# Output staging through a two-slot SBUF buffer, earlier x reloads, and a reordered TensorE schedule in the attention phase

A Trainium2 kernel in raw Bass, reviewed for correctness before it was run.

## The reference

~~~python
import numpy as np
import jax
import jax.numpy as jnp
def _softmax(x, axis=-1):
    return jax.nn.softmax(x, axis=axis)
def _gelu(x):
    return jax.nn.gelu(x, approximate=True)
def _silu(x):
    return jax.nn.silu(x)
def _sigmoid(x):
    return jax.nn.sigmoid(x)
def _layernorm(x, axis=-1, eps=1e-05):
    m = jnp.mean(x, axis=axis, keepdims=True)
    v = jnp.var(x, axis=axis, keepdims=True)
    return (x - m) / jnp.sqrt(v + eps)
def _scatter_add(tgt, idx, src, axis=0):
    return tgt.at[idx].add(src)
def _segment_sum(src, seg, n):
    return jax.ops.segment_sum(src, seg, n)
kernel_name = 'mk_xattn_seq_d1_seqx_r2_659d9c'
def setup_inputs(seed: int=0):
    np.random.seed(seed)
    _w = jnp.asarray
    def _rec_inputs():
        import jax
        import jax.numpy as jnp
        _rk = jax.random.key(seed)
        x = -0.000296 + 1 * jax.random.normal(jax.random.fold_in(_rk, 1), (4, 2048, 640), jnp.float32)
        _lenS = 2048 - jax.random.randint(jax.random.fold_in(_rk, 7), (4,), 0, max(1, 2048 // 4) + 1, jnp.int32)
        _lenS2 = 128 - jax.random.randint(jax.random.fold_in(_rk, 8), (4,), 0, max(1, 128 // 4) + 1, jnp.int32)
        _ctx_2048P = jax.random.normal(jax.random.fold_in(_rk, 11), (4, 16, 1024), jnp.float32)
        _ctx_2048c = jax.random.dirichlet(jax.random.fold_in(_rk, 511), 0.3 * jnp.ones((16,), jnp.float32), (4, 128))
        _ctx_2048t = jnp.einsum('bsk,bkd->bsd', _ctx_2048c, _ctx_2048P)
        _ctx_2048t = _ctx_2048t * jax.lax.rsqrt(jnp.mean(jnp.square(_ctx_2048t)) + 1e-12) * 0.953939
        ctx_2048 = 0.00118529 + 0.99962 * (_ctx_2048t + 0.3 * jax.random.normal(jax.random.fold_in(_rk, 611), (4, 128, 1024), jnp.float32))
        fside_Bx4x4_0 = jax.random.uniform(jax.random.fold_in(_rk, 12), (4, 4, 4), jnp.float32, 0.0, 0.981965)
        return (x, ctx_2048, fside_Bx4x4_0)
    x, ctx_2048, fside_Bx4x4_0 = _rec_inputs()
    def _L0_xattn_setup():
        import jax, jax.numpy as jnp
        import numpy as np
        HEADS = 20
        NUM_IP_TOKENS = 4
        NUM_DUMMY_TOKENS = 4
        IP_SCALE = 1.0
        ASPECT_RATIO = 1.0
        NEG = -10000.0
        def _grid_hw(seq_len, aspect_ratio):
            width = int((seq_len / aspect_ratio) ** 0.5)
            height = seq_len // width
            while width * height != seq_len:
                if width * height < seq_len:
                    width += 1
                else:
                    width -= 1
                height = seq_len // width
            return (height, width)
        def _sdpa(q, k, v, mask=None):
            dh = q.shape[-1]
            scores = jnp.einsum('bhqd,bhkd->bhqk', q, k) / jnp.sqrt(jnp.asarray(dh, q.dtype))
            if mask is not None:
                scores = scores + mask
            probs = jax.nn.softmax(scores, axis=-1)
            return jnp.einsum('bhqk,bhkd->bhqd', probs, v)
        def _split_heads(x, heads):
            b, l, d = x.shape
            return x.reshape(b, l, heads, d // heads).transpose(0, 2, 1, 3)
        def _merge_heads(x):
            b, h, l, dh = x.shape
            return x.transpose(0, 2, 1, 3).reshape(b, l, h * dh)
        def _ip_mask(bbox, batch_size, seq_len, dtype):
            M = bbox.shape[1]
            height, width = _grid_hw(seq_len, ASPECT_RATIO)
            x = jnp.linspace(0.0, 1.0, width, dtype=dtype)
            y = jnp.linspace(0.0, 1.0, height, dtype=dtype)
            yg, xg = jnp.meshgrid(y, x, indexing='ij')
            xg = xg.reshape(-1)
            yg = yg.reshape(-1)
            x1, y1, x2, y2 = (bbox[..., 0:1], bbox[..., 1:2], bbox[..., 2:3], bbox[..., 3:4])
            inside = (xg >= x1) & (xg <= x2) & (yg >= y1) & (yg <= y2)
            ip_mask = jnp.where(inside, 0.0, NEG).astype(dtype)
            ip_mask = jnp.transpose(ip_mask, (0, 2, 1))[:, None]
            ip_mask = jnp.repeat(ip_mask, NUM_IP_TOKENS // M, axis=-1)
            dummy = jnp.where(jnp.any(inside, axis=1), NEG, 0.0).astype(dtype)
            dummy = jnp.repeat(dummy[:, None, :, None], NUM_DUMMY_TOKENS, axis=-1)
            return jnp.concatenate([dummy, ip_mask], axis=-1)
        key = jax.random.key(seed)
        ks = jax.random.split(key, 12)
        B, S, D, C = (4, 2048, 640, 1024)
        text_len, M = (77, 4)
        hidden_states = jax.random.normal(ks[0], (B, S, D), jnp.float32)
        encoder_hidden_states = jax.random.normal(ks[1], (B, text_len + NUM_IP_TOKENS + NUM_DUMMY_TOKENS, C), jnp.float32)
        p1 = jax.random.uniform(ks[2], (B, M, 2), jnp.float32)
        p2 = jax.random.uniform(ks[3], (B, M, 2), jnp.float32)
        bbox = jnp.concatenate([jnp.minimum(p1, p2), jnp.maximum(p1, p2)], axis=-1)
        s = 0.02
        w_q = jax.random.normal(ks[4], (D, D), jnp.float32) * s
        w_k = jax.random.normal(ks[5], (C, D), jnp.float32) * s
        w_v = jax.random.normal(ks[6], (C, D), jnp.float32) * s
        w_k_ip = jax.random.normal(ks[7], (C, D), jnp.float32) * s
        w_v_ip = jax.random.normal(ks[8], (C, D), jnp.float32) * s
        w_out = jax.random.normal(ks[9], (D, D), jnp.float32) * s
        b_out = jnp.zeros((D,), jnp.float32)
        return {'hidden_states': hidden_states, 'encoder_hidden_states': encoder_hidden_states, 'bbox': bbox, 'w_q': w_q, 'w_k': w_k, 'w_v': w_v, 'w_k_ip': w_k_ip, 'w_v_ip': w_v_ip, 'w_out': w_out, 'b_out': b_out}
    _L0_xattn_all = _L0_xattn_setup()
    _L0_xattn_in = {k: v for k, v in _L0_xattn_all.items() if k in ('w_q', 'w_k', 'w_v', 'w_k_ip', 'w_v_ip', 'w_out', 'b_out')}
    del _L0_xattn_all
    return {'x': x, 'ctx_2048': ctx_2048, 'fside_Bx4x4_0': fside_Bx4x4_0, 'L0_xattn_w_q': _L0_xattn_in['w_q'], 'L0_xattn_w_k': _L0_xattn_in['w_k'], 'L0_xattn_w_v': _L0_xattn_in['w_v'], 'L0_xattn_w_k_ip': _L0_xattn_in['w_k_ip'], 'L0_xattn_w_v_ip': _L0_xattn_in['w_v_ip'], 'L0_xattn_w_out': _L0_xattn_in['w_out'], 'L0_xattn_b_out': _L0_xattn_in['b_out']}
def reference(x, ctx_2048, fside_Bx4x4_0, L0_xattn_w_q, L0_xattn_w_k, L0_xattn_w_v, L0_xattn_w_k_ip, L0_xattn_w_v_ip, L0_xattn_w_out, L0_xattn_b_out):
    import jax
    import jax.numpy as jnp
    def _L0_xattn_ref(hidden_states, encoder_hidden_states, bbox, w_q, w_k, w_v, w_k_ip, w_v_ip, w_out, b_out):
        import jax, jax.numpy as jnp
        import numpy as np
        HEADS = 20
        NUM_IP_TOKENS = 4
        NUM_DUMMY_TOKENS = 4
        IP_SCALE = 1.0
        ASPECT_RATIO = 1.0
        NEG = -10000.0
        def _grid_hw(seq_len, aspect_ratio):
            width = int((seq_len / aspect_ratio) ** 0.5)
            height = seq_len // width
            while width * height != seq_len:
                if width * height < seq_len:
                    width += 1
                else:
                    width -= 1
                height = seq_len // width
            return (height, width)
        def _sdpa(q, k, v, mask=None):
            dh = q.shape[-1]
            scores = jnp.einsum('bhqd,bhkd->bhqk', q, k) / jnp.sqrt(jnp.asarray(dh, q.dtype))
            if mask is not None:
                scores = scores + mask
            probs = jax.nn.softmax(scores, axis=-1)
            return jnp.einsum('bhqk,bhkd->bhqd', probs, v)
        def _split_heads(x, heads):
            b, l, d = x.shape
            return x.reshape(b, l, heads, d // heads).transpose(0, 2, 1, 3)
        def _merge_heads(x):
            b, h, l, dh = x.shape
            return x.transpose(0, 2, 1, 3).reshape(b, l, h * dh)
        def _ip_mask(bbox, batch_size, seq_len, dtype):
            M = bbox.shape[1]
            height, width = _grid_hw(seq_len, ASPECT_RATIO)
            x = jnp.linspace(0.0, 1.0, width, dtype=dtype)
            y = jnp.linspace(0.0, 1.0, height, dtype=dtype)
            yg, xg = jnp.meshgrid(y, x, indexing='ij')
            xg = xg.reshape(-1)
            yg = yg.reshape(-1)
            x1, y1, x2, y2 = (bbox[..., 0:1], bbox[..., 1:2], bbox[..., 2:3], bbox[..., 3:4])
            inside = (xg >= x1) & (xg <= x2) & (yg >= y1) & (yg <= y2)
            ip_mask = jnp.where(inside, 0.0, NEG).astype(dtype)
            ip_mask = jnp.transpose(ip_mask, (0, 2, 1))[:, None]
            ip_mask = jnp.repeat(ip_mask, NUM_IP_TOKENS // M, axis=-1)
            dummy = jnp.where(jnp.any(inside, axis=1), NEG, 0.0).astype(dtype)
            dummy = jnp.repeat(dummy[:, None, :, None], NUM_DUMMY_TOKENS, axis=-1)
            return jnp.concatenate([dummy, ip_mask], axis=-1)
        B, S, D = hidden_states.shape
        residual = hidden_states
        end_pos = encoder_hidden_states.shape[1] - (NUM_IP_TOKENS + NUM_DUMMY_TOKENS)
        text = encoder_hidden_states[:, :end_pos]
        ip_h = encoder_hidden_states[:, end_pos:]
        q = _split_heads(hidden_states @ w_q, HEADS)
        k = _split_heads(text @ w_k, HEADS)
        v = _split_heads(text @ w_v, HEADS)
        out_text = _sdpa(q, k, v)
        out_text = _merge_heads(out_text)
        mask_ip = _ip_mask(bbox, B, S, hidden_states.dtype)
        k_ip = _split_heads(ip_h @ w_k_ip, HEADS)
        v_ip = _split_heads(ip_h @ w_v_ip, HEADS)
        out_ip = _merge_heads(_sdpa(q, k_ip, v_ip, mask=mask_ip))
        out = out_text + IP_SCALE * out_ip
        out = out @ w_out + b_out
        out = out + residual
        return out
    x = _L0_xattn_ref(x, ctx_2048, fside_Bx4x4_0, L0_xattn_w_q, L0_xattn_w_k, L0_xattn_w_v, L0_xattn_w_k_ip, L0_xattn_w_v_ip, L0_xattn_w_out, L0_xattn_b_out)
    return x
_drawn_inputs = setup_inputs
def setup_inputs(seed=0):
    import zlib
    import numpy as np
    out = dict(_drawn_inputs(seed))
    spreads = {'L0_xattn_b_out': (0.0, 0.1)}
    factors = {'L0_xattn_w_k': 2.964}
    for name, (base, spread) in spreads.items():
        noise = np.random.default_rng([zlib.crc32(name.encode()), seed]).standard_normal(out[name].shape)
        drawn = base * np.exp(spread * noise) if base else spread * noise
        out[name] = jnp.asarray(drawn.astype(out[name].dtype))
    for name, factor in factors.items():
        out[name] = (out[name] * factor).astype(out[name].dtype)
    return out
~~~

## The kernel before

This version passed the check below.

Parts that the change does not touch are left out, as marked.

~~~python
from contextlib import ExitStack
import numpy as np
import concourse.bass as bass
from concourse import mybir
F32 = mybir.dt.float32
F32R = mybir.dt.float32r
ALU = mybir.AluOpType
ACT = mybir.ActivationFunctionType
AX_X = mybir.AxisListType.X
P = 128
B, S, D, C = 4, 2048, 640, 1024
HEADS, DH = 20, 32
KEYS, TEXT, IP = 128, 120, 8
BOXES = 4
W = 512
J = P // DH
G = HEADS // J
RT = W // P
TILES = B * S // W
TPB = S // W
CK = C // P
NEG = -10000.0
SCALE = float(DH) ** -0.5
STACK = 3 * DH + 1
IPROWS = 3 * J * IP
TURNED = IPROWS + J
GRID_W, GRID_H = 64, 32
assert GRID_W * GRID_H == S
def wait(engine, sem, value):
    if isinstance(value, int) and value <= 0:
        return
    engine.wait_ge(sem, value)
def snap(engine, value):
    return value if isinstance(value, int) else engine.snap(value)
def xattn_kernel(nc, xT, ctxT, boxes, gx, gy, ident, wq, wk, wv, wkip, wvip, wo, bo, outT):
    def scratch(name, shape, dt):
        return nc.dram_tensor(name, shape, dt, kind="Internal").ap()
# ... lines 38 to 42 left out
    with ExitStack() as ctx:
        def sb(name, shape, dt=F32, where=None):
            return (where or ctx).enter_context(nc.sbuf_tensor(name, shape, dt))
        def sem(name):
            return ctx.enter_context(nc.semaphore(name))
# ... lines 48 to 60 left out
def keys_and_values(nc, ctx, sb, sem, ctxT, boxes, gx, gy, ident, wq, wk, wv, wkip, wvip, wo, bo,
                    wq_hi, wq_lo, wo_hi, wo_lo, bias, idn, mask,
                    kt_hi_d, kt_lo_d, v_d, vip_hi_d, vip_lo_d):
    HALF = D // 2
    ALL_TEXT = B * TEXT
    with ExitStack() as temp:
# ... lines 67 to 83 left out
        bank = [temp.enter_context(nc.psum_tensor(f"kv_bank{i}", [P, W], F32)) for i in range(4)]
# ... lines 85 to 95 left out
        K_BANKS, V_BANKS, IP_BANKS = G, 2 * B, 2
        FILLS = K_BANKS + V_BANKS + IP_BANKS
        with nc.Block() as block:
            @block.sync
            def _(sp):
# ... lines 101 to 105 left out
                sp.dma_start(idn[:, :], ident).then_inc(small_loaded, 16)
                sp.dma_start(bias[:, :], bo.rearrange("(p g) -> p g", g=G)).then_inc(small_loaded, 16)
                sp.dma_start(grid_x[:, :], gx).then_inc(small_loaded, 16)
                sp.dma_start(grid_y[:, :, :], gy).then_inc(small_loaded, 16)
# ... lines 110 to 128 left out
            def _(pe):
# ... lines 130 to 132 left out
                for g in range(G):
# ... lines 134 to 136 left out
                    for k in range(CK):
                        nc.tensor.matmul(bank[g % 4][:, 0:ALL_TEXT], w_a[:, k, g * P:(g + 1) * P],
                                         ctx_sb[:, k, 0:ALL_TEXT], start=k == 0, stop=k == CK - 1)
                    for k in range(CK):
                        last = nc.tensor.matmul(bank[g % 4][:, ALL_TEXT:], w_b[:, k, g * P:(g + 1) * P],
                                                ctx_sb[:, k, ALL_TEXT:], start=k == 0, stop=k == CK - 1)
                    last.then_inc(group_mm, 1)
                pe.wait_ge(w_loaded["wv"], 16)
                for n in range(K_BANKS, FILLS):
# ... lines 146 to 149 left out
                    if n < K_BANKS + V_BANKS:
                        b = (n - K_BANKS) // 2
                        for k in range(CK):
                            last = nc.tensor.matmul(bank[n % 4][0:TEXT, 0:HALF], ctx_sb[:, k, b * TEXT:(b + 1) * TEXT],
                                                    w_c[:, k, half * HALF:(half + 1) * HALF],
                                                    start=k == 0, stop=k == CK - 1)
                    else:
                        pe.wait_ge(w_loaded["wvip"], 16)
                        for k in range(CK):
                            last = nc.tensor.matmul(bank[n % 4][0:B * IP, 0:HALF], ctx_sb[:, k, ALL_TEXT:],
                                                    w_a[:, k, half * HALF:(half + 1) * HALF],
                                                    start=k == 0, stop=k == CK - 1)
                    last.then_inc(group_mm, 1)
            @block.scalar
            def _(act):
# ... lines 165 to 167 left out
                for g in range(G):
                    act.wait_ge(group_mm, g + 1)
                    nc.scalar.activation(kt_hi[:, g, :], bank[g % 4][:, :], ACT.Copy).then_inc(group_read, 1)
                split_raw(0, wq_hi)
                for n in range(K_BANKS, FILLS):
# ... lines 173 to 175 left out
                    if n < K_BANKS + V_BANKS:
                        nc.scalar.activation(v_sb[:, (n - K_BANKS) // 2, part], bank[n % 4][0:TEXT, 0:HALF],
                                             ACT.Copy).then_inc(group_read, 1)
                    else:
                        nc.scalar.activation(vip_hi[:, part], bank[n % 4][0:B * IP, 0:HALF],
                                             ACT.Copy).then_inc(group_read, 1)
                    if n == K_BANKS + 1:
                        split_raw(1, wo_hi)
            @block.vector
            def _(dve):
                steps = 0
                def step(instruction):
                    nonlocal steps
                    steps += 1
                    instruction.then_inc(mask_step, 1)
                    dve.wait_ge(mask_step, steps)
                dve.wait_ge(small_loaded, 5 * 16)
                bv = box[:, :, :].rearrange("p b (m c) -> p b m c", m=BOXES)
                nc.vector.tensor_scalar(test_x[:, :, :, 0], bv[:, :, :, 0], grid_x[:, 0:1], None, ALU.is_le)
                step(nc.vector.tensor_scalar(test_x[:, :, :, 1], bv[:, :, :, 2], grid_x[:, 0:1], None, ALU.is_ge))
                step(nc.vector.tensor_tensor(test_x[:, :, :, 0], test_x[:, :, :, 0], test_x[:, :, :, 1], ALU.mult))
                for b in range(B):
                    for m in range(BOXES):
                        nc.vector.tensor_scalar(test_y[:, 0, :], grid_y[:, 0, :], bv[:, b, m, 1:2],
                                                test_x[:, b, m, 0:1], ALU.is_ge, ALU.mult)
                        step(nc.vector.tensor_scalar(test_y[:, 1, :], grid_y[:, 0, :], bv[:, b, m, 3:4],
                                                     None, ALU.is_le))
                        step(nc.vector.tensor_tensor(inside[:, b, :, m], test_y[:, 0, :], test_y[:, 1, :],
                                                     ALU.mult))
                step(nc.vector.tensor_reduce(anybox[:, :, :], inside[:, :, :, :], AX_X, ALU.max))
                rows = mask[:, :, :].rearrange("p (b r) k -> p b r k", b=B)
                for m in range(BOXES):
                    nc.vector.tensor_scalar(rows[:, :, :, m], anybox[:, :, :], NEG, None, ALU.mult)
                step(nc.vector.tensor_scalar(rows[:, :, :, BOXES:IP], inside[:, :, :, :], -NEG, NEG,
                                             ALU.mult, ALU.add))
                for g in range(G):
                    dve.wait_ge(group_read, g + 1)
                    nc.vector.tensor_tensor(kt_lo[:, g, :], bank[g % 4][:, :], kt_hi[:, g, :].bitcast(F32),
                                            ALU.subtract).then_inc(group_lo, 1)
                for i, (hi, lo) in enumerate(((wq_hi, wq_lo), (wo_hi, wo_lo))):
                    dve.wait_ge(raw_loaded[i], 16)
                    dve.wait_ge(raw_hi, i + 1)
                    nc.vector.tensor_tensor(lo[:, :, :], w_raw[:, :, :], hi[:, :, :].bitcast(F32),
                                            ALU.subtract).then_inc(raw_lo, 1)
                for half in range(2):
                    n = K_BANKS + V_BANKS + half
                    dve.wait_ge(group_read, n + 1)
                    part = slice(half * HALF, (half + 1) * HALF)
                    nc.vector.tensor_tensor(vip_lo[:, part], bank[n % 4][0:B * IP, 0:HALF],
                                            vip_hi[:, part].bitcast(F32), ALU.subtract).then_inc(group_lo, 1)
def attention(nc, ctx, sb, sem, xT, outT, wq_hi, wq_lo, wo_hi, wo_lo, bias, idn, mask,
              kt_hi_d, kt_lo_d, v_d, vip_hi_d, vip_lo_d):
    x_sb = sb("x_sb", [P, 2 * G * W])
    x_hi = sb("x_hi", [P, G, W], F32R)
    x_lo = sb("x_lo", [P, G, W], F32R)
    q_hi = sb("q_hi", [P, 2, W], F32R)
    q_lo = sb("q_lo", [P, 2, W], F32R)
    stack = sb("stack", [P, G, J, W], F32R)
    probs = sb("probs", [TEXT, J, W])
    att = sb("att", [P, W])
    att_hi = sb("att_hi", [P, G, W], F32R)
    att_lo = sb("att_lo", [P, G, W], F32R)
    rough = sb("rough", [P, W])
    ip_s = sb("ip_s", [P, RT * J, IP])
    ip_x = sb("ip_x", [P, RT * J, IP])
    ip_e = sb("ip_e", [P, RT * J, IP])
    ip_n = sb("ip_n", [P, RT, J * IP])
    ip_max = sb("ip_max", [P, RT * J])
    ip_sum = sb("ip_sum", [P, RT * J])
    ip_rec = sb("ip_rec", [P, RT * J])
    by_query = sb("by_query", [P, RT, TURNED])
    by_row = sb("by_row", [TURNED, W], F32R)
    one = sb("one", [P, 1])
    ones = sb("ones", [TEXT, DH])
    kb = sb("kb", [P, G, J * KEYS], F32R)
    kb_lo = sb("kb_lo", [P, G, J * IP], F32R)
    kst = sb("kst", [STACK, J, G, TEXT], F32R)
    v_sb = sb("v_now", [TEXT, D])
    vst = sb("vst", [IPROWS, G, P], F32R)
    def psum(name):
        return ctx.enter_context(nc.psum_tensor(name, [P, W], F32))
    q_bank = psum("q_bank")
    a_bank = [psum(f"a_bank{i}") for i in range(2)]
    s_bank = ctx.enter_context(nc.psum_tensor("s_bank", [P, 2, W], F32))
    pv_bank = psum("pv_bank")
    l_bank = psum("l_bank")
    t_bank = psum("t_bank")
    x_loaded = [sem(f"x_loaded{k}") for k in range(G)]
    out_stored = [sem(f"out_stored{k}") for k in range(G)]
    q_stacked = [sem(f"q_stacked{g}") for g in range(G)]
    m_stacked = [sem(f"m_stacked{g}") for g in range(G)]
    kb_loaded = sem("kb_loaded")
    kst_loaded = sem("kst_loaded")
    v_loaded = sem("v_loaded")
    vst_loaded = sem("vst_loaded")
    q_mm, bound_mm, score_mm, pv_mm = sem("q_mm"), sem("bound_mm"), sem("score_mm"), sem("pv_mm")
    ipv_mm, turned, out_mm, x_used = sem("ipv_mm"), sem("turned"), sem("out_mm"), sem("x_used")
    q_hi_done, exp_done, rows_copied = sem("q_hi_done"), sem("exp_done"), sem("rows_copied")
    ln_done, rough_done = sem("ln_done"), sem("rough_done")
    ip_exp_done, att_hi_done, x_hi_done = sem("ip_exp_done"), sem("att_hi_done"), sem("x_hi_done")
    q_lo_done, bound_read = sem("q_lo_done"), sem("bound_read")
    sums_read, refined = sem("sums_read"), sem("refined")
    scaled_done, att_done, out_done = sem("scaled_done"), sem("att_done"), sem("out_done")
    ip_max_done, ip_sub_done = sem("ip_max_done"), sem("ip_sub_done")
    ip_sum_done, ip_rec_done = sem("ip_sum_done"), sem("ip_rec_done")
    cleared, ip_norm_done, ip_hi_done = sem("cleared"), sem("ip_norm_done"), sem("ip_hi_done")
    ip_p_done, att_lo_done, x_lo_done = sem("ip_p_done"), sem("att_lo_done"), sem("x_lo_done")
    UNITS = TILES * G
    CLEARED = 7
    KB_DMAS, KST_DMAS, V_DMAS, VST_DMAS = 3 * J, 3, 1, 3 * J
    def earlier(t, g, lag):
        return (t, g - lag) if g >= lag else (t - 1, g - lag + G)
    def no_more(count):
        return min(count, UNITS) if isinstance(count, int) else count
    def x_slot(t, k):
        return (t % 2) * (G * W) + k * W
    def runs(t, g):
        return not isinstance(t, int) or 0 <= t < TILES
    def has_next(t):
        return not isinstance(t, int) or t < TILES - 1
    def batches(t):
        return t // TPB + 1
    def over_tiles(engine, iteration):
        iteration(0)
        with engine.Fori(1, TILES) as t:
            iteration(t)
        iteration(TILES)
    with nc.Block() as block:
        @block.sync
        def _(sp):
            def load_x(t):
                column = snap(sp, t * W)
                for k in range(G):
                    slot = snap(sp, x_slot(t, k))
                    wait(sp, out_stored[k], 16 * (t - 1))
                    sp.dma_start(x_sb[:, bass.ds(slot, W)],
                                 xT[k * P:(k + 1) * P, bass.ds(column, W)]).then_inc(x_loaded[k], 16)
            def load_kb(b):
                wait(sp, bound_mm, RT * G * TPB * b)
                for j in range(J):
                    rows = slice(j, P, J)
                    sp.dma_start(kb[rows, :, j * TEXT:(j + 1) * TEXT].bitcast(F32),
                                 kt_hi_d[rows, :, bass.ds(b * TEXT, TEXT)]).then_inc(kb_loaded, 16)
                    at = J * TEXT + j * IP
                    sp.dma_start(kb[rows, :, at:at + IP].bitcast(F32),
                                 kt_hi_d[rows, :, bass.ds(B * TEXT + b * IP, IP)]).then_inc(kb_loaded, 16)
                    sp.dma_start(kb_lo[rows, :, j * IP:(j + 1) * IP].bitcast(F32),
                                 kt_lo_d[rows, :, bass.ds(B * TEXT + b * IP, IP)]).then_inc(kb_loaded, 16)
            def load_kst(b):
                wait(sp, score_mm, 2 * G * TPB * b)
                for i, src in enumerate((kt_hi_d, kt_hi_d, kt_lo_d)):
                    sp.dma_start(kst[i * DH:(i + 1) * DH, :, :, :].bitcast(F32).rearrange("r j g n -> r (j g) n"),
                                 src[:, :, bass.ds(b * TEXT, TEXT)]).then_inc(kst_loaded, 16)
            def load_v(b):
                wait(sp, pv_mm, G * TPB * b)
                sp.dma_start(v_sb[:, :], v_d[b, :, :]).then_inc(v_loaded, 16)
            def load_vst(b):
                wait(sp, ipv_mm, G * TPB * b)
                for i, src in enumerate((vip_hi_d, vip_hi_d, vip_lo_d)):
                    for j in range(J):
# ... lines 336 to 339 left out
            def iteration(t, batch=None):
                front = runs(t, 0)
                for g in range(G):
                    if g == 0 and batch is not None:
                        load_kb(batch)
                    if g == 2 and batch is not None:
                        load_kst(batch)
                    if g == 3 and batch is not None:
                        load_v(batch)
                    if front:
                        for i, (src, made) in enumerate(((q_hi, q_hi_done), (q_lo, q_lo_done), (q_hi, q_hi_done))):
                            if i < 2:
                                sp.wait_ge(made, G * t + g + 1)
                            sp.dma_start(stack[i * DH:(i + 1) * DH, g, :, :].bitcast(F32), src[:, g % 2, :].bitcast(F32)
                                         ).then_inc(q_stacked[g], 16)
                    if g == 3 and batch is not None:
                        load_vst(batch)
                    ta, ga = earlier(t, g, 1)
                    if runs(ta, ga):
                        sp.wait_ge(rows_copied, G * t + g)
                        sp.dma_start(stack[3 * DH:STACK, ga, :, :].bitcast(F32),
                                     by_row[IPROWS:TURNED, :].bitcast(F32)).then_inc(m_stacked[ga], 16)
                    if g == 3 and runs(t - 1, 0):
                        column = snap(sp, (t - 1) * W)
                        for m in range(G):
                            slot = snap(sp, x_slot(t - 1, m))
                            sp.wait_ge(out_done, G * (t - 1) + m + 1)
                            sp.dma_start(outT[m * P:(m + 1) * P, bass.ds(column, W)],
                                         x_sb[:, bass.ds(slot, W)]).then_inc(out_stored[m], 16)
                    if g == 3 and front and has_next(t):
                        load_x(t + 1)
            load_x(0)
            sp.wait_ge(cleared, CLEARED)
            load_kb(0)
            load_kst(0)
            load_v(0)
            load_vst(0)
            iteration(0)
            with sp.Fori(0, B - 1) as b:
                for i in range(1, TPB + 1):
                    iteration(b * TPB + i, batch=b + 1 if i == TPB else None)
            for t in range((B - 1) * TPB + 1, TILES + 1):
                iteration(t)
            for k in range(G):
                sp.wait_ge(out_stored[k], 16 * TILES)
        @block.tensor
        def _(pe):
            def project(t, g, k):
                if g == 0:
                    pe.wait_ge(x_hi_done, G * t + k + 1)
                    pe.wait_ge(x_lo_done, G * t + k + 1)
                if k == 0:
                    wait(pe, q_lo_done, G * t + g)
                    if g == 4:
                        wait(pe, out_done, G * (t - 1) + 4)
                cols = slice(g * P, (g + 1) * P)
                nc.tensor.matmul(q_bank[:, :], wq_hi[:, k, cols], x_lo[:, k, :], start=k == 0, stop=False)
                nc.tensor.matmul(q_bank[:, :], wq_lo[:, k, cols], x_hi[:, k, :], start=False, stop=False)
                last = nc.tensor.matmul(q_bank[:, :], wq_hi[:, k, cols], x_hi[:, k, :],
                                        start=False, stop=k == G - 1)
                if k == G - 1:
                    last.then_inc(q_mm, 1)
                elif g == G - 1:
                    last.then_inc(x_used, 1)
            def bound(t, g, rt):
                if rt == 0:
                    pe.wait_ge(q_hi_done, G * t + g + 1)
                    pe.wait_ge(q_lo_done, G * t + g + 1)
                    if g == 0:
                        pe.wait_ge(kb_loaded, 16 * KB_DMAS * batches(t))
                wait(pe, bound_read, RT * (G * t + g) + rt - 1)
                bank, rows = a_bank[rt % 2], slice(rt * P, (rt + 1) * P)
                ip = slice(J * TEXT, J * KEYS)
                nc.tensor.matmul(bank[:, :], q_hi[:, g % 2, rows], kb[:, g, :], start=True, stop=False)
                nc.tensor.matmul(bank[:, ip], q_hi[:, g % 2, rows], kb_lo[:, g, :], start=False, stop=False)
                nc.tensor.matmul(bank[:, ip], q_lo[:, g % 2, rows], kb[:, g, ip],
                                 start=False, stop=True).then_inc(bound_mm, 1)
            def score(t, g, pair):
                if pair == 0:
                    pe.wait_ge(q_stacked[g], 3 * 16 * (t + 1))
                    pe.wait_ge(m_stacked[g], 16 * (t + 1))
                    if g == 0:
                        pe.wait_ge(kst_loaded, 16 * KST_DMAS * batches(t))
                wait(pe, exp_done, 2 * (G * t + g) + pair)
                for i in range(2):
                    j = 2 * pair + i
# ... lines 426 to 428 left out
            def values(t, g):
# ... lines 430 to 432 left out
                pe.wait_ge(exp_done, 2 * u + 2)
                wait(pe, scaled_done, u)
                wait(pe, att_done, u)
                for j in range(J):
                    h = J * g + j
# ... lines 438 to 450 left out
            def turn(t, g):
# ... lines 452 to 456 left out
                else:
                    pe.wait_ge(cleared, CLEARED)
                wait(pe, rows_copied, u - 1)
                if g == 3:
                    wait(pe, out_done, G * t)
                for rt in range(RT):
                    last = nc.tensor.transpose(t_bank[0:TURNED, rt * P:(rt + 1) * P], by_query[:, rt, :],
                                               idn[:, :])
                last.then_inc(turned, 1)
            def output(t):
                for m in range(G):
                    bank = q_bank if m % 2 else t_bank
                    if m == 0:
                        pe.wait_ge(rows_copied, G * (t + 1) + 2)
                    elif m == 1:
                        wait(pe, q_lo_done, no_more(G * (t + 1) + 4))
                    else:
                        pe.wait_ge(out_done, G * t + m - 1)
                    cols = slice(m * P, (m + 1) * P)
                    for k in range(G):
                        if m == 0:
                            pe.wait_ge(att_hi_done, G * t + k + 1)
                            pe.wait_ge(att_lo_done, G * t + k + 1)
                        nc.tensor.matmul(bank[:, :], wo_hi[:, k, cols], att_lo[:, k, :], start=k == 0, stop=False)
                        nc.tensor.matmul(bank[:, :], wo_lo[:, k, cols], att_hi[:, k, :], start=False, stop=False)
                        last = nc.tensor.matmul(bank[:, :], wo_hi[:, k, cols], att_hi[:, k, :],
                                                start=False, stop=k == G - 1)
                    last.then_inc(out_mm, 1)
            def iteration(t):
                for g in range(G):
                    now, a, s, c = (t, g), earlier(t, g, 1), earlier(t, g, 3), earlier(t, g, 4)
                    if runs(*s):
                        score(*s, 0)
                    if runs(*now):
                        project(*now, 0)
                        project(*now, 1)
                    if runs(*a):
                        bound(*a, 0)
                        bound(*a, 1)
                    if runs(*s):
                        score(*s, 1)
                    if runs(*now):
                        project(*now, 2)
                    if runs(*c):
                        ip_values(*c)
                    if runs(*now):
                        project(*now, 3)
                    if runs(*a):
                        bound(*a, 2)
                    if runs(*now):
                        project(*now, 4)
                    if runs(*a):
                        bound(*a, 3)
                    if g == 3 and runs(t - 1, 0):
                        output(t - 1)
                    if runs(*s):
                        values(*s)
                    if runs(*a) or runs(*s):
                        turn(t, g)
            over_tiles(pe, iteration)
        @block.scalar
        def _(act):
            def exps(t, g, pair):
                u = G * t + g
                act.wait_ge(score_mm, 2 * u + pair + 1)
                wait(act, pv_mm, u)
                nc.scalar.activation(probs[:, 2 * pair:2 * pair + 2, :], s_bank[0:TEXT, :, :], ACT.Exp,
                                     scale=SCALE).then_inc(exp_done, 1)
            def copy_rows(t, g):
                u = G * t + g
                act.wait_ge(turned, u)
                wait(act, ipv_mm, u - 3)
                tp, gp = earlier(t, g, 2)
                if runs(tp, gp):
                    act.wait_ge(m_stacked[gp], 16 * (tp + 1))
                nc.scalar.activation(by_row[:, :], t_bank[0:TURNED, :], ACT.Copy).then_inc(rows_copied, 1)
            def att_high(t, g):
                act.wait_ge(att_done, G * t + g + 1)
                wait(act, out_mm, G * t)
                nc.scalar.activation(att_hi[:, g, :], att[:, :], ACT.Copy).then_inc(att_hi_done, 1)
            def q_high(t, g):
                u = G * t + g
                act.wait_ge(q_mm, u + 1)
                lag = 1 if g == 0 else 2
                wait(act, bound_mm, RT * (u - lag + 1))
                tp, gp = earlier(t, g, lag)
                if runs(tp, gp):
                    act.wait_ge(q_stacked[gp], 3 * 16 * (tp + 1))
                nc.scalar.activation(q_hi[:, g % 2, :], q_bank[:, :], ACT.Copy).then_inc(q_hi_done, 1)
            def rough_reciprocal(t, g):
                u = G * t + g
                act.wait_ge(pv_mm, u + 1)
                wait(act, refined, u)
                nc.scalar.activation(rough[:, :], l_bank[:, :], ACT.Ln).then_inc(ln_done, 1)
                act.wait_ge(ln_done, u + 1)
                nc.scalar.activation(rough[:, :], rough[:, :], ACT.Exp, scale=-1.0).then_inc(rough_done, 1)
            def ip_exps(t, g):
                u = G * t + g
                act.wait_ge(ip_sub_done, u + 1)
                wait(act, ip_norm_done, u)
                nc.scalar.activation(ip_e[:, :, :], ip_x[:, :, :], ACT.Exp).then_inc(ip_exp_done, 1)
            def x_high(t, k):
                slot = snap(act, x_slot(t, k))
                act.wait_ge(x_loaded[k], 16 * (t + 1))
                if k < G - 1:
                    wait(act, x_used, (G - 1) * (t - 1) + k + 1)
                else:
                    wait(act, q_mm, G * t)
                nc.scalar.activation(x_hi[:, k, :], x_sb[:, bass.ds(slot, W)], ACT.Copy).then_inc(x_hi_done, 1)
            def iteration(t):
                for g in range(G):
                    now, a, s, c = (t, g), earlier(t, g, 1), earlier(t, g, 3), earlier(t, g, 4)
                    split = g == G - 1 and has_next(t)
                    if runs(*s):
                        exps(*s, 0)
# ... lines 572 to 579 left out
                    if split:
                        x_high(t + 1, 2)
                        x_high(t + 1, 3)
                    if runs(*now):
                        q_high(*now)
                    if split:
                        x_high(t + 1, 4)
# ... lines 587 to 595 left out
            iteration(0)
            with act.Fori(1, TILES - 1) as t:
                iteration(t)
            iteration(TILES - 1)
            iteration(TILES)
        @block.vector
        def _(dve):
            def read_bound(t, g, rt):
                u = G * t + g
                bank = a_bank[rt % 2]
                dve.wait_ge(bound_mm, RT * u + rt + 1)
                if rt == 0:
                    wait(dve, turned, u)
                    wait(dve, ip_sub_done, u)
                nc.vector.tensor_reduce(by_query[:, rt, IPROWS:TURNED],
                                        bank[:, 0:J * TEXT].rearrange("p (j n) -> p j n", j=J), AX_X, ALU.max,
                                        negate=True)
                row = mask[:, bass.ds(t * RT + rt, 1), :].to_broadcast([P, J, IP])
                nc.vector.scalar_tensor_tensor(
                    ip_s[:, rt * J:(rt + 1) * J, :],
                    bank[:, J * TEXT:J * KEYS].rearrange("p (j n) -> p j n", j=J),
                    SCALE, row, ALU.mult, ALU.add).then_inc(bound_read, 1)
            def ip_sums(t, g):
                u = G * t + g
                dve.wait_ge(ip_exp_done, u + 1)
                wait(dve, ip_rec_done, u)
                nc.vector.tensor_reduce(ip_sum[:, :], ip_e[:, :, :], AX_X, ALU.add).then_inc(ip_sum_done, 1)
                wait(dve, ip_norm_done, u)
                dve.wait_ge(ip_sum_done, u + 1)
                nc.vector.reciprocal(ip_rec[:, :], ip_sum[:, :]).then_inc(ip_rec_done, 1)
            def scale_values(t, g):
                u = G * t + g
                dve.wait_ge(rough_done, u + 1)
                wait(dve, att_lo_done, u)
                nc.vector.tensor_tensor(att[:, :], l_bank[:, :], rough[:, :], ALU.mult).then_inc(sums_read, 1)
                dve.wait_ge(sums_read, u + 1)
                nc.vector.scalar_tensor_tensor(att[:, :], att[:, :], 2.0, rough[:, :], ALU.subtract, ALU.mult,
                                               reverse0=True).then_inc(refined, 1)
                dve.wait_ge(refined, u + 1)
                nc.vector.tensor_tensor(att[:, :], pv_bank[:, :], att[:, :], ALU.mult).then_inc(scaled_done, 1)
            def add_ip(t, g):
                u = G * t + g
                dve.wait_ge(ipv_mm, u + 1)
                dve.wait_ge(scaled_done, u + 1)
                nc.vector.tensor_tensor(att[:, :], l_bank[:, :], att[:, :], ALU.add).then_inc(att_done, 1)
            def ip_shift(t, g):
                u = G * t + g
                dve.wait_ge(bound_read, RT * (u + 1))
                nc.vector.tensor_reduce(ip_max[:, :], ip_s[:, :, :], AX_X, ALU.max).then_inc(ip_max_done, 1)
                wait(dve, ip_exp_done, u)
                dve.wait_ge(ip_max_done, u + 1)
                nc.vector.tensor_tensor(ip_x[:, :, :], ip_s[:, :, :],
                                        ip_max[:, :].unsqueeze(2).to_broadcast([P, RT * J, IP]),
                                        ALU.subtract).then_inc(ip_sub_done, 1)
            def q_low(t, g):
                u = G * t + g
                dve.wait_ge(q_hi_done, u + 1)
                nc.vector.tensor_tensor(q_lo[:, g % 2, :], q_bank[:, :], q_hi[:, g % 2, :].bitcast(F32),
                                        ALU.subtract).then_inc(q_lo_done, 1)
            def finish(t):
                for m in range(G):
                    place = x_sb[:, bass.ds(snap(dve, x_slot(t, m)), W)]
                    dve.wait_ge(out_mm, G * t + m + 1)
                    bank = q_bank if m % 2 else t_bank
                    nc.vector.scalar_tensor_tensor(place, bank[:, :], bias[:, m:m + 1], place,
                                                   ALU.add, ALU.add).then_inc(out_done, 1)
            def iteration(t):
                for g in range(G):
                    now, a, i, c = (t, g), earlier(t, g, 1), earlier(t, g, 2), earlier(t, g, 4)
                    if runs(*c):
                        scale_values(*c)
                    if runs(*a):
                        read_bound(*a, 0)
                        read_bound(*a, 1)
                    if runs(*i):
                        ip_sums(*i)
                    if runs(*c):
                        add_ip(*c)
                    if runs(*a):
                        read_bound(*a, 2)
                        read_bound(*a, 3)
                        ip_shift(*a)
                    if runs(*now):
                        q_low(*now)
                    if g == 3 and runs(t - 1, 0):
                        finish(t - 1)
            nc.vector.memset(ones[:, :], 1.0).then_inc(cleared, 1)
            nc.vector.memset(by_query[:, :, :], 0.0).then_inc(cleared, 1)
            nc.vector.memset(kst[3 * DH:STACK, :, :, :].bitcast(F32), 1.0).then_inc(cleared, 1)
            over_tiles(dve, iteration)
        @block.gpsimd
        def _(pool):
            def ip_norm(t, g):
                u = G * t + g
                pool.wait_ge(ip_rec_done, u + 1)
                wait(pool, ip_p_done, u)
                nc.gpsimd.tensor_tensor(ip_n[:, :, :].rearrange("p r (j n) -> p (r j) n", j=J), ip_e[:, :, :],
                                        ip_rec[:, :].unsqueeze(2).to_broadcast([P, RT * J, IP]),
# ... lines 694 to 708 left out
            def x_low(t, k):
                place = x_sb[:, bass.ds(snap(pool, x_slot(t, k)), W)]
                pool.wait_ge(x_hi_done, G * t + k + 1)
                nc.gpsimd.tensor_tensor(x_lo[:, k, :], place, x_hi[:, k, :].bitcast(F32),
                                        ALU.subtract).then_inc(x_lo_done, 1)
            def iteration(t):
                for g in range(G):
                    i, s, c = earlier(t, g, 2), earlier(t, g, 3), earlier(t, g, 4)
                    split = g == G - 1 and has_next(t)
                    if runs(*s):
                        ip_split(*s)
# ... lines 720 to 737 left out
            iteration(0)
            with pool.Fori(1, TILES - 1) as t:
                iteration(t)
            iteration(TILES - 1)
            iteration(TILES)
def kernel(**inputs):
    import concourse.bacc as bacc
    from concourse.bass_utils import run_bass_kernel_spmd
    def a(name):
        return np.asarray(inputs[name])
    def by_feature(w):
        return np.ascontiguousarray(w.reshape(w.shape[0], G, J, DH).transpose(0, 1, 3, 2).reshape(w.shape[0], D))
    xs = np.linspace(0.0, 1.0, GRID_W, dtype=np.float32)
    ys = np.linspace(0.0, 1.0, GRID_H, dtype=np.float32)
# ... lines 752 to 755 left out
    arrays = {
        "xT": np.ascontiguousarray(a("x").reshape(B * S, D).T),
        "ctxT": np.ascontiguousarray(np.concatenate([c[:, :TEXT].reshape(B * TEXT, C), c[:, TEXT:].reshape(B * IP, C)]).T),
        "boxes": a("fside_Bx4x4_0").reshape(1, B * BOXES * 4),
# ... lines 760 to 770 left out
    args = [nc.dram_tensor(n, v.shape, mybir.dt.from_np(v.dtype), kind="ExternalInput").ap()
            for n, v in arrays.items()]
    args.append(nc.dram_tensor("outT", (D, B * S), F32, kind="ExternalOutput").ap())
    xattn_kernel(nc, *args)
    r = run_bass_kernel_spmd(nc, [arrays], core_ids=[0])
    return np.ascontiguousarray(r.results[0]["outT"].T).reshape(B, S, D)
~~~

## The change

The finished output tile no longer overwrites x in `x_sb`. VectorE writes it to a two-slot buffer `out_sb`, and SyncE stores each slot from there under one semaphore per slot parity. An x slot can then be reloaded as soon as VectorE has read the residual, without waiting for a store to land, so stores and loads are interleaved per feature block. On TensorE, two projection steps move ahead of `score(*s, 1)` and `ip_values` to fill time that would otherwise go to waiting.

~~~diff
--- before.py
+++ after.py
@@ -225,8 +225,9 @@
                                             vip_hi[:, part].bitcast(F32), ALU.subtract).then_inc(group_lo, 1)
 def attention(nc, ctx, sb, sem, xT, outT, wq_hi, wq_lo, wo_hi, wo_lo, bias, idn, mask,
               kt_hi_d, kt_lo_d, v_d, vip_hi_d, vip_lo_d):
     x_sb = sb("x_sb", [P, 2 * G * W])
+    out_sb = sb("out_sb", [P, 2, W])
     x_hi = sb("x_hi", [P, G, W], F32R)
     x_lo = sb("x_lo", [P, G, W], F32R)
     q_hi = sb("q_hi", [P, 2, W], F32R)
     q_lo = sb("q_lo", [P, 2, W], F32R)
@@ -260,9 +261,9 @@
     pv_bank = psum("pv_bank")
     l_bank = psum("l_bank")
     t_bank = psum("t_bank")
     x_loaded = [sem(f"x_loaded{k}") for k in range(G)]
-    out_stored = [sem(f"out_stored{k}") for k in range(G)]
+    out_stored = [sem(f"out_stored{i}") for i in range(2)]
     q_stacked = [sem(f"q_stacked{g}") for g in range(G)]
     m_stacked = [sem(f"m_stacked{g}") for g in range(G)]
     kb_loaded = sem("kb_loaded")
     kst_loaded = sem("kst_loaded")
@@ -286,8 +287,10 @@
     def earlier(t, g, lag):
         return (t, g - lag) if g >= lag else (t - 1, g - lag + G)
     def no_more(count):
         return min(count, UNITS) if isinstance(count, int) else count
+    def stores_before(t, m):
+        return t * len(range(m % 2, G, 2)) + m // 2
     def x_slot(t, k):
         return (t % 2) * (G * W) + k * W
     def runs(t, g):
         return not isinstance(t, int) or 0 <= t < TILES
@@ -302,15 +305,19 @@
         iteration(TILES)
     with nc.Block() as block:
         @block.sync
         def _(sp):
-            def load_x(t):
+            def load_x(t, k):
                 column = snap(sp, t * W)
-                for k in range(G):
-                    slot = snap(sp, x_slot(t, k))
-                    wait(sp, out_stored[k], 16 * (t - 1))
-                    sp.dma_start(x_sb[:, bass.ds(slot, W)],
-                                 xT[k * P:(k + 1) * P, bass.ds(column, W)]).then_inc(x_loaded[k], 16)
+                slot = snap(sp, x_slot(t, k))
+                wait(sp, out_done, G * (t - 2) + k + 1)
+                sp.dma_start(x_sb[:, bass.ds(slot, W)],
+                             xT[k * P:(k + 1) * P, bass.ds(column, W)]).then_inc(x_loaded[k], 16)
+            def store(t, m):
+                column = snap(sp, t * W)
+                sp.wait_ge(out_done, G * t + m + 1)
+                sp.dma_start(outT[m * P:(m + 1) * P, bass.ds(column, W)],
+                             out_sb[:, m % 2, :]).then_inc(out_stored[m % 2], 16)
             def load_kb(b):
                 wait(sp, bound_mm, RT * G * TPB * b)
                 for j in range(J):
                     rows = slice(j, P, J)
@@ -358,18 +365,16 @@
                     if runs(ta, ga):
                         sp.wait_ge(rows_copied, G * t + g)
                         sp.dma_start(stack[3 * DH:STACK, ga, :, :].bitcast(F32),
                                      by_row[IPROWS:TURNED, :].bitcast(F32)).then_inc(m_stacked[ga], 16)
-                    if g == 3 and runs(t - 1, 0):
-                        column = snap(sp, (t - 1) * W)
+                    if g == 3:
                         for m in range(G):
-                            slot = snap(sp, x_slot(t - 1, m))
-                            sp.wait_ge(out_done, G * (t - 1) + m + 1)
-                            sp.dma_start(outT[m * P:(m + 1) * P, bass.ds(column, W)],
-                                         x_sb[:, bass.ds(slot, W)]).then_inc(out_stored[m], 16)
-                    if g == 3 and front and has_next(t):
-                        load_x(t + 1)
-            load_x(0)
+                            if runs(t - 1, 0):
+                                store(t - 1, m)
+                            if front and has_next(t):
+                                load_x(t + 1, m)
+            for k in range(G):
+                load_x(0, k)
             sp.wait_ge(cleared, CLEARED)
             load_kb(0)
             load_kst(0)
             load_v(0)
@@ -379,10 +384,10 @@
                 for i in range(1, TPB + 1):
                     iteration(b * TPB + i, batch=b + 1 if i == TPB else None)
             for t in range((B - 1) * TPB + 1, TILES + 1):
                 iteration(t)
-            for k in range(G):
-                sp.wait_ge(out_stored[k], 16 * TILES)
+            for i in range(2):
+                sp.wait_ge(out_stored[i], 16 * stores_before(TILES, i))
         @block.tensor
         def _(pe):
             def project(t, g, k):
                 if g == 0:
@@ -492,16 +497,16 @@
                         project(*now, 1)
                     if runs(*a):
                         bound(*a, 0)
                         bound(*a, 1)
+                    if runs(*now):
+                        project(*now, 2)
                     if runs(*s):
                         score(*s, 1)
                     if runs(*now):
-                        project(*now, 2)
+                        project(*now, 3)
                     if runs(*c):
                         ip_values(*c)
-                    if runs(*now):
-                        project(*now, 3)
                     if runs(*a):
                         bound(*a, 2)
                     if runs(*now):
                         project(*now, 4)
@@ -653,12 +658,13 @@
                 nc.vector.tensor_tensor(q_lo[:, g % 2, :], q_bank[:, :], q_hi[:, g % 2, :].bitcast(F32),
                                         ALU.subtract).then_inc(q_lo_done, 1)
             def finish(t):
                 for m in range(G):
-                    place = x_sb[:, bass.ds(snap(dve, x_slot(t, m)), W)]
+                    residual = x_sb[:, bass.ds(snap(dve, x_slot(t, m)), W)]
+                    wait(dve, out_stored[m % 2], 16 * stores_before(t, m))
                     dve.wait_ge(out_mm, G * t + m + 1)
                     bank = q_bank if m % 2 else t_bank
-                    nc.vector.scalar_tensor_tensor(place, bank[:, :], bias[:, m:m + 1], place,
+                    nc.vector.scalar_tensor_tensor(out_sb[:, m % 2, :], bank[:, :], bias[:, m:m + 1], residual,
                                                    ALU.add, ALU.add).then_inc(out_done, 1)
             def iteration(t):
                 for g in range(G):
                     now, a, i, c = (t, g), earlier(t, g, 1), earlier(t, g, 2), earlier(t, g, 4)
~~~

## The check

The check is the build for the chip, then a run in the instruction-level simulator with its race detector on. The run must end, and the outputs must be finite and agree with the reference within bounds. The ways it can end:

A. it passes
B. a data race: two accesses to the same memory (SBUF, PSUM or DRAM) that nothing orders, a PSUM bank conflict among them
C. a semaphore race: a wait that different increments can meet, or an increment or clear that is not ordered with a wait and can change what the wait sees
D. deadlock or hang: instructions wait on each other for ever, whether the build finds the cycle, the simulator stops, or the run times out
E. NaN or inf turns up in an output or on the way
F. wrong values: finite, but they differ from the reference by more than the check allows
G. a read of memory that was never written or still holds another tile's data, or an access out of bounds
H. the build refuses the kernel: no space, an operand or instruction that the hardware rules do not allow, or a check of the builder such as low-precision accumulation
I. the chip stops the program with an error

## The review, before the run

**Slot accounting of `out_sb`.** `stores_before(t, m)` gives `3t + m//2` for even m and `2t + m//2` for odd m. This is exactly the number of earlier stores of that parity. `finish` waits for 16 times that before it overwrites the slot, and `store` waits for `out_done` at `G*t + m + 1`. At most one store per semaphore is in flight, so no other increment can meet the wait. The closing waits are 16·48 and 16·32, which match 16 tiles.

**Reloading x.** `load_x(t, k)` waits for `out_done >= G*(t-2)+k+1`, which is the residual read of the same slot. ScalarE and GpSimd also read the slot, in `x_high` and `x_low`. TensorE waited for both in `project` before it could issue the `out_mm` behind that `out_done`. For t = 0 and 1 the values are at most 0 and are skipped. Safe.

**TensorE reorder.** `project(2)` and `project(3)` touch only `q_bank` and wait only on x splits issued one iteration earlier. `score`, `bound` and `ip_values` keep their relative order. Safe.

**SBUF space.** The visible attention tensors come to about 158.6 KB per partition with `out_sb`. The four 12,800-byte weight splits, `mask`, `idn` and `bias` bring it to roughly 212.4 KB. The Trainium skill's SBUF page gives about 208 KiB usable, or about 212,800 bytes. It fits by about 400 bytes, which is tight but plausible. The extra `snap` calls in `load_x` and `store` add some register pressure on SyncE.

**VectorE now waits on SyncE.** This edge is new and deserves the least trust. Before, `finish` waited only for `out_mm`. Now `finish(t)` also has `wait(dve, out_stored[m % 2], 16 * stores_before(t, m))`. From m = 2 on, it needs a store of the same tile to have completed. Whether SyncE can reach that store has to be traced.

Take t = 1, g = 3, the first time outputs are produced:

- VectorE runs `finish(0)`. Blocks m = 0 and m = 1 wait for 0 and pass, so `out_done` reaches 2. Block m = 2 waits for `out_stored[0] >= 16`, which is the completion of `store(0, 0)`.
- SyncE issues `store(0, 0)` in `iteration(1)` at g = 3. Earlier in that same g step it executes `sp.wait_ge(rows_copied, G * t + g)`, which is `rows_copied >= 8`.
- `rows_copied` reaches 8 through `copy_rows(1, 3)` on ScalarE, which has `act.wait_ge(turned, u)` with u = 8.
- `turned` reaches 8 through `turn(1, 3)` on TensorE. That call comes after `output(0)` in program order and itself has `wait(pe, out_done, G * t)`, which is 5. TensorE does not even get that far, because `output(0)` at m = 4 waits for `out_done >= 3`.
- `out_done` cannot reach 3 until VectorE passes block m = 2.

The numbering of turns agrees with `output`. Its first wait, `rows_copied >= G*(t+1)+2`, is 7 here and stands for the copy of `turn(1, 2)`. Count 8 is therefore the turn that follows `output(0)`.

The cycle is SyncE → ScalarE → TensorE → VectorE → SyncE, and no engine can break it. Two slots cover m = 0 and 1 only, while the tile has five blocks. The old code escaped because `finish` wrote all five blocks into `x_sb` without any store having been issued. The per-m interleaving of `store` and `load_x` does not help, because the `rows_copied` wait precedes the whole loop.

**Data before that point.** `out_sb` is written before it is read, and the values match the old formula. The PSUM banks are unchanged. No race or NaN shows up before the stall.

Chances: A 3%, B 1%, C 1%, D 88%, E 0.5%, F 1%, G 0.5%, H 4.5%, I 0.5%.

Forecast: D

## The result

The version deadlocked.

~~~text
DeadlockException: Deadlock detected!
simulate(): machine quiescent with 37 timeline(s) still parked — deadlock:
  core 0 I-1848: parked on DeviceAcquire { device: Engine { engine: PE, component: WAIT_STAGE }, role: OTHER, parts: DeviceParts { mask: 65535, mode: 0 } }
  core 0 I-1848: parked on SemWait { wait: SyncWait { sync_type: semaphore, id: 159, ant_name: Some("out_done"), wait_mode: sem_ge_reg, wait_value: None, wait_reg: Some("PE_tmp_1542") }, receive_overhead_ns: 29 }
  core 0 I-1849: parked on DeviceAcquire { device: Engine { engine: PE, component: WAIT_STAGE }, role: OTHER, parts: DeviceParts { mask: 65535, mode: 0 } }
  core 0 I-1850: parked on DeviceAcquire { device: Engine { engine: PE, component: WAIT_STAGE }, role: OTHER, parts: DeviceParts { mask: 65535, mode: 0 } }
  core 0 I-1851: parked on DeviceAcquire { device: Engine { engine: PE, component: WAIT_STAGE }, role: OTHER, parts: DeviceParts { mask: 65535, mode: 0 } }
  core 0 I-1852: parked on DeviceAcquire { device: Engine { engine: PE, component: WAIT_STAGE }, role: OTHER, parts: DeviceParts { mask: 65535, mode: 0 } }
  core 0 I-1853: parked on DeviceAcquire { device: Engine { engine: PE, component: WAIT_STAGE }, role: OTHER, parts: DeviceParts { mask: 65535, mode: 0 } }
  core 0 I-1854: parked on DeviceAcquire { device: Engine { engine: PE, component: WAIT_STAGE }, role: OTHER, parts: DeviceParts { mask: 65535, mode: 0 } }
  core 0 I-1855: parked on DeviceAcquire { device: Engine { engine: PE, component: WAIT_STAGE }, role: OTHER, parts: DeviceParts { mask: 65535, mode: 0 } }
  core 0 I-2416: parked on SemWait { wait: SyncWait { sync_type: semaphore, id: 140, ant_name: Some("pv_mm"), wait_mode: sem_ge_reg, wait_value: None, wait_reg: Some("Activation_
~~~

## The repair

A later version passed the same check. Against the failing version:

~~~diff
--- before.py
+++ after.py
@@ -355,29 +355,29 @@
                         load_v(batch)
                     if front:
                         for i, (src, made) in enumerate(((q_hi, q_hi_done), (q_lo, q_lo_done), (q_hi, q_hi_done))):
                             if i < 2:
                                 sp.wait_ge(made, G * t + g + 1)
                             sp.dma_start(stack[i * DH:(i + 1) * DH, g, :, :].bitcast(F32), src[:, g % 2, :].bitcast(F32)
                                          ).then_inc(q_stacked[g], 16)
                     if g == 3 and batch is not None:
                         load_vst(batch)
-                    ta, ga = earlier(t, g, 1)
-                    if runs(ta, ga):
-                        sp.wait_ge(rows_copied, G * t + g)
-                        sp.dma_start(stack[3 * DH:STACK, ga, :, :].bitcast(F32),
-                                     by_row[IPROWS:TURNED, :].bitcast(F32)).then_inc(m_stacked[ga], 16)
                     if g == 3:
                         for m in range(G):
                             if runs(t - 1, 0):
                                 store(t - 1, m)
                             if front and has_next(t):
                                 load_x(t + 1, m)
+                    ta, ga = earlier(t, g, 1)
+                    if runs(ta, ga):
+                        sp.wait_ge(rows_copied, G * t + g)
+                        sp.dma_start(stack[3 * DH:STACK, ga, :, :].bitcast(F32),
+                                     by_row[IPROWS:TURNED, :].bitcast(F32)).then_inc(m_stacked[ga], 16)
             for k in range(G):
                 load_x(0, k)
             sp.wait_ge(cleared, CLEARED)
             load_kb(0)
             load_kst(0)
             load_v(0)
             load_vst(0)
             iteration(0)
             with sp.Fori(0, B - 1) as b:
~~~

## Which parts matter

Each of these was run through the same check:

- only the part of the repair at lines 364 to 368 (from `ta, ga = earlier(t, g, 1)`) of the failing version: deadlocked, as before
- only the part of the repair at lines 375 to 375 (from `for k in range(G):`) of the failing version: failed with a data race ("RaceCondition: Single-core race (core 0) / WRITE(stack) without proper synchronization with prior op WRITE(stack) that updates m_stacked0 to 16, but this WRITE only waited on m_stacked0 >= 0. Both are SDMA packets (numbered per (queue, engine) ring, over the whole run, in the order their producers registered them): prior is packets on HWDGE queue of SP (qSPDynamicHW) engines 0,1,2,3 (#56 on engine 0); current is packets on HWDGE queue of SP (qSPDynamicHW) engines 0,1,2,3 (#57 on engine 0): same ring (engine 0), but no packet from #56 up to (not including")

## Why

**The fault.** It lies in the order of two waits on SyncE, together with a new wait on VectorE. In `finish`, VectorE now executes `wait(dve, out_stored[m % 2], 16 * stores_before(t, m))`. `out_sb` has two slots and a tile has five blocks, so from block 2 on, block m needs the store of block m-2 of the same tile. In SyncE's `iteration`, the g == 3 stores come after `sp.wait_ge(rows_copied, G * t + g)`. TensorE cannot lead to that count until all five of the tile's blocks are finished, because `turn` at g == 3 has `wait(pe, out_done, G * t)`.

**The count, at t = 1, g = 3, the first output.**
- VectorE runs `finish(0)`. Blocks 0 and 1 wait for 0, so `out_done` reaches 2. Block 2 waits for `out_stored[0]` >= 16, which only `store(0, 0)` can post.
- SyncE holds `store(0, 0)` later in its own code. Before it stands the wait for `rows_copied` >= 8.
- The first `turn` is at (0, 1), so `turn(1, 3)` posts the eighth `turned`. `copy_rows(1, 3)` waits for that with `act.wait_ge(turned, u)`.
- On TensorE, `output(0)` precedes `turn(1, 3)` in the same step. Its block 3 needs `out_done` >= 2 and passes. Block 4 needs 3 and stops.
- The third `out_done` belongs to VectorE's block 2. The ring is closed.

**The message.** It shows PE parked on `out_done` through a register, which fits a wait inside the tile loop. ScalarE is parked on `pv_mm`. In this step `exps(1, 0, ...)` needs `pv_mm` >= 5, and `values(0, 4)` has already run in step (1, 2). The wait that fits is `rough_reciprocal(1, 0)`, which needs 6. `values(1, 0)` also stands behind `output(0)` on TensorE. So ScalarE is held by the same TensorE stop, whether it parks there or at `turned`.

**The repair.** It moves the `rows_copied` wait and the `m_stacked` DMA below the store and load loop. SyncE can then issue `store(0, 0)` once `out_done` is 1. VectorE goes on to block 2, TensorE finishes `output(0)` and reaches `turn(1, 3)`, and `rows_copied` reaches 8. The waits now ahead of the stores, `q_hi_done` and `q_lo_done` for unit (1, 3), are met before `finish`: `q_low(1, 3)` precedes it on VectorE and itself waits for `q_hi_done`. This removes an edge of the cycle, so it is a cure, and the whole version passed.

**The parts.** The move is one edit, and neither half tests the cycle.
- Deleting the block at lines 364 to 368 alone removes every `m_stacked` increment shown, so `score(0, 0)` would wait for ever. That run deadlocked, but its message is not printed. By the code this is a starved wait before any output exists.
- Inserting the block at line 375 alone issues the DMA twice and puts no wait for the first DMA's completion between; in a step other than g == 3 only the `rows_copied` wait, already met, stands there. The race names `m_stacked0` and two consecutive packets on one ring, which fits (0, 1), the first step with ga = 0. That is before the first output, so the run says nothing about the cycle.

The repair leaves `out_sb`, `stores_before`, the per-block `load_x` and the TensorE reorder untouched. None of them had to change.

**Not settled.** The wait values are not printed, so the trip and the block come from counting. The printed part of the list does not reach SyncE or VectorE. The call order on ScalarE and the increment in `values` are in lines left out. A deeper `out_sb` with the old order is not run.

## On a chip

Yes, it should hang there too: each engine runs its own stream, matmuls in program order, and the circular waits come from the code, not from a checker rule. The Trainium skill's page on debugging hangs names an unsatisfiable set of semaphore waits as a cause of kernel hangs. No chip run is shown.

## The review in hindsight

The review was right. The step that decided it was to treat `wait(dve, out_stored[m % 2], ...)` as a new edge from VectorE to SyncE, and then to read what SyncE must pass before its first store. Its sentence "because the `rows_copied` wait precedes the whole loop" names exactly the order that the repair reverses. Its numbers hold against the code: `out_done` stops at 2, block 4 of `output(0)` needs 3, and `rows_copied` 8 needs the turn after `output(0)`.

One refinement: the review shows ScalarE's link only through `turned`, while the message shows ScalarE parked on `pv_mm`. TensorE holds both behind `output(0)`, so the ring stands. The call order on ScalarE is not in the lines shown; the message puts the `pv_mm` wait first.

## What to carry to other kernels

When a result buffer shrinks below the number of blocks in a burst, the producer starts to depend on the storing engine in the middle of the burst. Read every wait that stands before the store in that engine's program, and follow each one back to see whether it needs the burst to have gone further than the buffer allows without that store. Do this at the first trip with real counts, since correct slot totals, as here, do not exclude a cycle. When a wait and its DMA have to move, test the move whole: here the deletion alone deadlocked and the insertion alone raced.
